# A change to a kernel

A Trainium2 kernel in raw Bass. Each change is traced through the code before it is run; then its result is given, and at the end why.

## The inputs

The reference program's inputs, by name, type and shape:

~~~text
x: float32 [16, 56, 56, 192]
L0_conv_ln1_w: float32 [192]
L0_conv_ln1_b: float32 [192]
L0_conv_qkv_w: float32 [192, 576]
L0_conv_qkv_b: float32 [576]
L0_conv_proj_w: float32 [192, 192]
L0_conv_proj_b: float32 [192]
L0_conv_ln2_w: float32 [192]
L0_conv_ln2_b: float32 [192]
L0_conv_mlp_w1: float32 [192, 768]
L0_conv_mlp_b1: float32 [768]
L0_conv_mlp_w2: float32 [768, 192]
L0_conv_mlp_b2: float32 [192]
L1_conv_x_proj_weight: float32 [4, 44, 192]
L1_conv_dt_projs_weight: float32 [4, 192, 12]
L1_conv_dt_projs_bias: float32 [4, 192]
L1_conv_A_logs: float32 [768, 16]
L1_conv_Ds: float32 [768]
L1_conv_ln_weight: float32 [192]
L1_conv_ln_bias: float32 [192]
~~~

## The kernel

This version passes the check below. Parts that the changes do not touch are left out, as marked.

~~~python
from contextlib import ExitStack
import concourse.bass as bass
from concourse import mybir
ALU = mybir.AluOpType
ACT = mybir.ActivationFunctionType
AX_X = mybir.AxisListType.X
F32 = mybir.dt.float32
BF16 = mybir.dt.bfloat16
C = 192
HC = C // 2
IMG = 56
L = IMG * IMG
WS, SHIFT, NH = 7, 3, 6
HD = C // NH
WT = WS * WS
UW = IMG // WS
UT = UW * WT
PT = 2 * WT
WP = 64
# ... lines 20 to 26 left out
NS = 16
RANK = 12
LN_EXP = "natural_log_exp_and_others"
TT = 2 * IMG
NT = L // TT
GT = 4
def hold(eng, sem, value, fence):
    eng.wait_ge(sem, value)
    eng.sem_inc(fence, 1)
def build_layer0(nc, io, xn, n_units):
    x_win, w_qkv, w_proj, w1, w2, cols0, cols1, b1c, pb, ident = io
    xrow = xn.rearrange("a p t -> (a p) t")
    with ExitStack() as ctx:
        sb = lambda name, shape, dt=F32: ctx.enter_context(nc.sbuf_tensor("a_" + name, shape, dt))
        sem = lambda name: ctx.enter_context(nc.semaphore(name))
        ps = ctx.enter_context(nc.psum_tensor("a_psum", [128, 8, 512], F32))
# ... lines 43 to 46 left out
        cols = sb("cols", [HC, 6])
# ... lines 48 to 50 left out
        id_sb = sb("id_sb", [128, 128])
# ... lines 52 to 82 left out
        x_in = [sem("a_x_in0"), sem("a_x_in1")]
        x1_out = [sem("a_x1_out0"), sem("a_x1_out1")]
        ready = sem("a_ready")
# ... lines 86 to 108 left out
        fence = sem("layer0_fence")
        block = ctx.enter_context(nc.Block())
        @block.sync
        def _(sp):
# ... lines 113 to 116 left out
            for dst, src in ((wp_sb[:], w_proj.rearrange("(a p) n -> p a n", a=2)),
# ... lines 118 to 120 left out
                sp.dma_start(dst, src).then_inc(w_in, 16)
            def load(u, par):
                src = x_win[bass.ds(u * UT, UT), :].rearrange("(t p) c -> p t c", p=PT)
                sp.dma_start(x_sb[:, par], src).then_inc(x_in[par], 16)
            def store(u, par):
                dst = xrow[:, bass.ds(u * UT + SHIFT * IMG, UT)]
                sp.dma_start(dst[0:128], x1T[:, par]).then_inc(x1_out[par], 16)
# ... lines 128 to 130 left out
                sp.dma_start(low[:, :, SHIFT:SHIFT + mid], lows[0:64]).then_inc(x1_out[par], 16)
                sp.dma_start(low[:, :, SHIFT + mid:IMG], lows[64:128, :, 0:end]).then_inc(x1_out[par], 16)
                sp.dma_start(low[:, :, 0:SHIFT], lows[64:128, :, end:mid]).then_inc(x1_out[par], 16)
# ... lines 134 to 152 left out
        def _(pool):
            pool.wait_ge(w_in, 16 * 13)
            def step(u, half, par, first, is_last):
                pool.wait_ge(x_in[par], 16 * half + 16)
                if not first:
                    pool.wait_ge(x2_done, 2 * u)
                nc.gpsimd.tensor_tensor(xpb[:], x_sb[:, par], pb_sb[:].unsqueeze(1).to_broadcast([PT, NPAIR, C]),
                                        ALU.add).then_inc(xpb_done, 1)
            units(pool, step, lambda *a: None)
        @block.vector
        def _(dve):
# ... lines 164 to 166 left out
            nc.vector.memset(eps_sb[:], LN_EPS).then_inc(ready, 1)
# ... lines 168 to 183 left out
            def norm1(u, half, par):
                dve.wait_ge(x_in[par], 16 * half + 16)
# ... lines 186 to 188 left out
            def front(u, q):
                n = NPAIR * u + q
                dve.wait_ge(s_full, n + 1)
                nc.vector.tensor_reduce(mx[:, q], scores(q), AX_X, ALU.max).then_inc(max_done, 1)
# ... lines 193 to 195 left out
            def back(u, q):
                n = NPAIR * u + q
                dve.wait_ge(exp_done, n + 1)
                nc.vector.tensor_reduce(sm[:, q], probs(q), AX_X, ALU.add).then_inc(sum_done, 1)
# ... lines 200 to 202 left out
                nc.vector.tensor_tensor(probs(q), probs(q), rs[:, q].unsqueeze(3).to_broadcast([128, 3, 2, WT]),
                                        ALU.mult).then_inc(prob_done, 1)
            norm1(0, 0, 0)
            def step(u, half, par, first, is_last):
# ... lines 207 to 215 left out
                for f in range(2):
                    for w in range(2):
                        for hh in range(2):
                            src = ps[WP * w:WP * w + WT, 2 + f, 0:2 * C].rearrange("p (e h c) -> p e h c", e=2, h=2)
# ... lines 220 to 236 left out
                for e in range(2):
                    dve.wait_ge(pj_full, 2 * u + e + 1)
                    nc.vector.tensor_tensor(x2[:, 2 * e:2 * e + 2, :], xpb[:, 2 * e:2 * e + 2, :],
                                            ps[0:PT, 6 + e, 0:2 * C].rearrange("p (t c) -> p t c", t=2),
                                            ALU.add).then_inc(x2_done, 1)
# ... lines 242 to 247 left out
        def _(act):
            act.wait_ge(w_in, 16 * 13)
            act.wait_ge(ready, 1)
# ... lines 251 to 276 left out
            def result(u, half, par):
                act.wait_ge(m2_full, 2 * u + 1)
                act.wait_ge(x1_out[par], 64 * half + 64)
                rows = x1T[:, par].rearrange("p (i c) -> p i c", i=WS)
# ... lines 281 to 295 left out
            def step(u, half, par, first, is_last):
                if not first:
                    rstd_of(1, u - 1)
                for e in range(4):
# ... lines 300 to 302 left out
                    nc.scalar.activation(qkT[:, e, :], ps[0:HC, 4 + e, 0:UT], ACT.Identity,
                                         bias=cols[:, QKB + e:QKB + e + 1]).then_inc(qk_evac, 1)
# ... lines 305 to 330 left out
        def _(pe):
            pe.wait_ge(w_in, 16 * 13)
            pe.wait_ge(ready, 1)
# ... lines 334 to 362 left out
            def mlp_out(u, a, third):
# ... lines 364 to 371 left out
                if third == 2:
                    if a == 0:
                        for t in range(NPAIR):
                            mm = pe.matmul(ps[:, 6, PT * t:PT * t + PT], x2[:, t, 0:128], id_sb[0:PT, 0:PT],
                                           start=False, stop=(t == NPAIR - 1))
                    else:
                        for t in (0, 2, 1, 3):
                            mm = pe.matmul(ps[part(t // 2), 7, PT * (t % 2):PT * (t % 2) + PT], x2[:, t, 128:C],
                                           id_sb[0:PT, 0:PT], start=False, stop=(t % 2 == 1))
# ... lines 381 to 395 left out
            def step(u, half, par, first, is_last):
                pe.wait_ge(xn_done, u + 1)
                for e in (0, 2):
                    for f in range(2):
                        if e and not first:
                            pe.wait_ge(x2_done, 2 * u - 1 + f)
                        pe.matmul(ps[0:HC, 4 + e + f, 0:UT], wqkv_sb[:, 0, HC * (e + f):HC * (e + f) + HC], xnT[:, 0, :, 0:WT],
                                  start=True, stop=False)
                    for f in range(2):
                        mm = pe.matmul(ps[0:HC, 4 + e + f, 0:UT], wqkv_sb[part(f), 1, HC * (e + f):HC * (e + f) + HC],
# ... lines 406 to 409 left out
                pair = lambda rows, a, e: xnT[rows, a, 2 * e:2 * e + 2, :].rearrange("p w k -> p (w k)")
                for e in (0, 2):
                    at = slice(C * (e // 2), C * (e // 2) + C)
                    for f in range(2):
                        pe.matmul(ps[:, 2 + f, at], pair(slice(0, 128), 0, e + f), wqkv_sb[:, 0, 2 * C:3 * C],
                                  start=True, stop=False)
                    for f in range(2):
                        mm = pe.matmul(ps[:, 2 + f, at], pair(part(f), 1, e + f), wqkv_sb[part(f), 1, 2 * C:3 * C],
# ... lines 418 to 431 left out
                for q in range(NPAIR + 1):
                    if q < NPAIR:
# ... lines 434 to 436 left out
                        hold(pe, prob_done, n + 1, fence)
                        for r in range(3):
                            mm = pe.transpose(ps[:, 2 + q % 2, 128 * r:128 * r + 128], prob[:, q, r].rearrange("p h k -> p (h k)"),
                                              id_sb[:, :])
# ... lines 441 to 443 left out
                    if q >= 1:
                        hold(pe, pt_evac, NPAIR * u + q, fence)
# ... lines 446 to 474 left out
CT = 784
HT = CT // 2
NCHK = L // CT
KC = 2 * C + 64
NPR = NS // 2
POOL_PAIRS = (3, 5, 7)
POOL_STEPS = (3, 5, 7, 11, 13, 15, 19, 23)
DVE_STEPS = tuple(s for s in range(3 * NPR) if s not in POOL_STEPS)
CLAMP = 20.0
def after(eng, sem, value):
    if not isinstance(value, int) or value > 0:
# ... lines 486 to 493 left out
def build_prep(nc, io, xn, dts, us, bcs, bps, n_img):
    xpr, dtwT, wbc, dtb = io
    xrow = xn.rearrange("a p t -> (a p) t")
    TILES, PAIRS = 6, NCHK
# ... lines 498 to 500 left out
    with ExitStack() as ctx:
        sb = lambda name, shape, dt=F32: ctx.enter_context(nc.sbuf_tensor("p_" + name, shape, dt))
        sem = lambda name: ctx.enter_context(nc.semaphore("p_" + name))
        ps = ctx.enter_context(nc.psum_tensor("p_psum", [128, 4, 1024], F32))
        slot = lambda k: ps[:, k % 2, :].rearrange("p (h z) -> p h z", h=2)[:, :, 0:HT]
        bank = lambda k, h: ps[:, k % 2, 512 * h:512 * h + HT]
        l_ps = lambda j: ps[:, 2 + j % 2, :].rearrange("p (h z) -> p h z", h=2)[:, :, 0:HT]
# ... lines 508 to 512 left out
        top = sb("top", [128, 1])
        xm = sb("xm", [128, 2, 3, L])
        xb = sb("xb", [128, 4, 2, HT])
        cap = sb("cap", [128, 2, 2, HT])
        e_t = sb("e_t", [128, 3, 2, HT])
        m_t = sb("m_t", [128, 2, 2, HT])
        dt_o = sb("dt_o", [128, 2, 3, 2, HT])
        u_o = sb("u_o", [128, 2, 3, CT])
        bc_o = sb("bc_o", [128, 2, 2, HT])
        rem = sb("rem", [128, CT])
        xt = sb("xt", [128, 2, 3, CT])
        parts = sb("parts", [128, 2, 3, CT], BF16)
        w_in, w_mm, w_done, consts = sem("w_in"), sem("w_mm"), sem("w_done"), sem("consts")
        x_in = [sem("x_in0"), sem("x_in1")]
# ... lines 527 to 535 left out
        fence = sem("fence")
        block = ctx.enter_context(nc.Block())
        def order(rows, par, k, o, c, h, n):
            if o == 0:
                return xm[rows, par, k, CT * c + HT * h:CT * c + HT * h + n]
            return xt[rows, c % 2, k, HT * h:HT * h + n]
# ... lines 542 to 559 left out
        def _(sp):
# ... lines 561 to 566 left out
            def load(b, par, which):
                top_rows = SHIFT * IMG
                for k, p0, p1, lo in which:
                    src = xrow[lo:lo + p1 - p0]
                    sp.dma_start(xm[p0:p1, par, k, top_rows:L],
                                 src[:, bass.ds(b * L + top_rows, L - top_rows)]).then_inc(x_in[par], 16)
                    sp.dma_start(xm[p0:p1, par, k, 0:top_rows], src[:, bass.ds(b * L + L, top_rows)]).then_inc(x_in[par], 16)
            def store(b, c):
                g = PAIRS * b + c
                t = slice(CT * c, CT * c + CT)
                for j in range(TILES):
                    o, k = j // 3, j % 3
                    rows = lambda dst: dst[bass.ds(2 * b + o, 1), 128 * k:128 * k + 128, t].rearrange("u p t -> p (u t)")
                    hold(sp, dt_done, TILES * g + j + 1, fence)
                    sp.dma_start(rows(dts), dt_o[:, o, k].rearrange("p h t -> p (h t)")).then_inc(dt_out[j], 16)
                    hold(sp, u_done, TILES * g + j + 1, fence)
                    sp.dma_start(rows(us), u_o[:, o, k]).then_inc(u_out[j], 16)
                hold(sp, bc_done, g + 1, fence)
                sp.dma_start(bcs[bass.ds(2 * b, 2), :, t].rearrange("u p t -> (u p) t"),
                             bc_o[:, c % 2].rearrange("p h t -> p (h t)")).then_inc(bc_out[c % 2], 16)
            def store_parts(b, c):
                g = PAIRS * b + c
                t = slice(CT * c, CT * c + CT)
                hold(sp, low_done, g + 1, fence)
                for o in range(2):
                    for d in range(2):
                        dst = bps[bass.ds(2 * b + o, 1), d, :, :, t].rearrange("u k n t -> n (u k) t")
                        at = 64 * o + 32 * d
                        sp.dma_start(dst, parts[at:at + NS, c % 2]).then_inc(bp_out[c % 2], 16)
            def body(b, par, last):
                for c in range(PAIRS):
                    if c == 0 and not (isinstance(b, int) and b == 0):
                        hold(sp, raw_full, PER_IMG * b, fence)
                        hold(sp, u_done, TILES * PAIRS * b, fence)
# ... lines 601 to 605 left out
                    elif not (isinstance(b, int) and b == 0):
# ... lines 607 to 618 left out
        def _(pe):
# ... lines 620 to 634 left out
            def body(b, par, last):
                pe.wait_ge(x_in[par], images_in(b, par))
                for k in range(PER_IMG):
# ... lines 638 to 641 left out
                    if j < TILES:
                        o, m0 = j // 3, 128 * (j % 3)
                        for h in range(2):
                            pe.matmul(bank(k, h), wk[:, o, 0, m0:m0 + 128], order(slice(0, 128), par, 0, o, c, h, HT),
                                      start=True, stop=False)
                        pe.matmul(bank(k, 0), wk[0:64, o, 1, m0:m0 + 128], order(slice(0, 64), par, 1, o, c, 0, HT),
                                  start=False, stop=True)
                        pe.matmul(bank(k, 1), wk[64:128, o, 2, m0:m0 + 128], order(slice(64, 128), par, 2, o, c, 1, HT),
                                  start=False, stop=True).then_inc(raw_full, 1)
                    else:
                        for h in range(2):
                            for o in range(2):
                                pe.matmul(bank(k, h)[64 * o:64 * o + 64, :], wk[:, o, 0, 2 * C:KC],
                                          order(slice(0, 128), par, 0, o, c, h, HT), start=True, stop=False)
                            for o in range(2):
                                mm = pe.matmul(bank(k, h)[64 * o:64 * o + 64, :], wk[0:64, o, 1, 2 * C:KC],
                                               order(slice(0, 64), par, 1, o, c, h, HT), start=False, stop=True)
# ... lines 659 to 661 left out
        def _(act):
# ... lines 663 to 677 left out
            def clamp(b, c, j):
# ... lines 679 to 681 left out
                nc.scalar.activation(cap[:, j % 2], xb[:, n_of(c, j) % 4], ACT.Relu, scale=-1.0,
                                     bias=top[:, 0:1]).then_inc(cap_done, 1)
            def grow(b, c, j):
# ... lines 685 to 687 left out
                nc.scalar.activation(e_t[:, j % 3], cap[:, j % 2], ACT.Exp, scale=-1.0,
                                     bias=top[:, 0:1]).then_inc(e_done, 1)
# ... lines 690 to 694 left out
            def body(b, par, last):
                for n in range(PER_CHUNK):
                    for piece, ahead in ((lift, 2), (grow, 1)):
                        at = step(b, n + ahead, last)
                        if at:
                            piece(*at)
                    logs(*step(b, n, last))
                    at = step(b, n + 2, last)
                    if at:
                        clamp(*at)
# ... lines 705 to 710 left out
        def _(dve):
            nc.vector.memset(one[:], 1.0)
            nc.vector.memset(top[:], CLAMP).then_inc(consts, 1)
# ... lines 714 to 722 left out
            def quad(b, c, j):
# ... lines 724 to 727 left out
                nc.vector.scalar_tensor_tensor(m_t[:, j % 2], e, -2.0, e, ALU.add, ALU.mult).then_inc(m_done, 1)
            def body(b, par, last):
                for c in range(PAIRS):
                    g = PAIRS * b + c
                    for j in range(TILES):
                        n, o = TILES * g + j, j // 3
                        l = l_ps(j)
                        at = step(b, n_of(c, j) + 1, last)
                        if at:
                            quad(*at)
                        dve.wait_ge(l_done, n + 1)
                        dve.wait_ge(m_done, n + 1)
                        nc.vector.scalar_tensor_tensor(l, m_t[:, j % 2], -0.5, l, ALU.mult, ALU.max).then_inc(p_done, 1)
# ... lines 741 to 749 left out
        def _(pool):
            def times_x(b, par, c, j):
# ... lines 752 to 755 left out
                nc.gpsimd.tensor_tensor(u_o[:, o, k, :], dt, order(slice(0, 128), par, k, o, c, 0, CT),
                                        ALU.mult).then_inc(u_done, 1)
            def turn(b, par, c, k):
                g = PAIRS * b + c
                if k == 0:
                    if c == 0:
                        hold(pool, x_in[par], images_in(b, par), fence)
                    if not (isinstance(g, int) and g < 2):
                        hold(pool, u_done, TILES * (g - 1), fence)
                        hold(pool, raw_full, PER * (g - 1), fence)
                cols = xm[:, par, k, :].rearrange("p (r w) -> p w r", r=IMG)[:, CT * c // IMG:CT * (c + 1) // IMG, :]
                nc.gpsimd.tensor_copy(xt[:, c % 2, k, :].rearrange("p (w r) -> p w r", r=IMG), cols).then_inc(turned, 1)
            def split(b, c, part):
# ... lines 769 to 771 left out
                if part == 0:
                    after(pool, bp_out[c % 2], 64 * (PAIRS // 2 * b + c // 2))
                    hold(pool, bc_done, g + 1, fence)
# ... lines 775 to 779 left out
                elif part == 2:
                    hold(pool, rem_done, g + 1, fence)
# ... lines 782 to 785 left out
            def body(b, par, last):
                pool.wait_ge(x_in[par], images_in(b, par))
                for c in range(PAIRS):
                    for j in range(TILES):
# ... lines 790 to 793 left out
                        elif not (isinstance(b, int) and b == 0):
                            times_x(b - 1, 1 - par, PAIRS - 1, TILES - 1)
                        if j in (0, 1, 3):
                            if c + 1 < PAIRS:
                                turn(b, par, c + 1, (0, 1, 3).index(j))
                            elif not last:
                                turn(b + 1, 1 - par, 0, (0, 1, 3).index(j))
                        if j in (1, 2, 3, 4):
                            if c:
                                split(b, c - 1, j - 1)
                            elif not (isinstance(b, int) and b == 0):
                                split(b - 1, PAIRS - 1, j - 1)
                if last:
                    times_x(b, par, PAIRS - 1, TILES - 1)
                    for part in range(4):
                        split(b, PAIRS - 1, part)
# ... lines 810 to 817 stand in the diff
    STEPS = 3 * NPR
    MULS = len(DVE_STEPS)
    RH, RP, RB, RG = 6, 8, 4, 2
    LEAD, LAG = 2, 6
    N_IN = 16 * 9
    with ExitStack() as ctx:
        sb = lambda name, shape, dt=F32: ctx.enter_context(nc.sbuf_tensor("c_" + name, shape, dt))
        sem = lambda name: ctx.enter_context(nc.semaphore("c_" + name))
        ps = ctx.enter_context(nc.psum_tensor("c_psum", [128, 4096], F32))
        b_ps = ps[:, 0:CT]
        cuts = ((0, 512), (512, CT))
        dA = lambda s: ps[:, 1024 + 1024 * (s % 2):1024 + 1024 * (s % 2) + CT + 2]
        data = slice(1, CT + 1)
        Y = lambda g: ps[:, 3072 + 512 * (g % 2):3072 + 512 * (g % 2) + HT]
        sel_f = sb("sel_f", [3 * NS, NPR, 128])
        sel = sb("sel", [3 * NS, NPR, 128], BF16)
        red = sb("red", [128, 64])
        same = sb("same", [128, 128])
        a_neg = sb("a_neg", [128, 4, STEPS])
        carry = sb("carry", [128, 2, STEPS])
        dt_u = sb("dt_u", [128, 2, 3, CT])
        u_u = sb("u_u", [128, 2, 3, CT])
        c_u = sb("c_u", [128, 2, NPR, CT])
        bp_u = sb("bp_u", [128, 2, len(POOL_PAIRS), CT])
        br_u = sb("br_u", [3 * NS, 2, CT], BF16)
        dbx = sb("dbx", [128, RB, CT + 2])
        dbp = sb("dbp", [128, RG, CT + 2])
# ... lines 845 to 851 stand in the diff
        prod_done, red_done, y_evac = sem("prod_done"), sem("red_done"), sem("y_evac")
        y_out = [sem(f"y_out{c}") for c in range(NCHK)]
        fence = sem("fence")
        block = ctx.enter_context(nc.Block())
        def opens(w):
            return w % (2 * NCHK) < NCHK
        def unit_of(w):
            o, c, d = w // (2 * NCHK), w // 2 % NCHK, w % 2
            return o, (c if d == 0 else NCHK - 1 - c), d
        @block.sync
        def _(sp):
            sp.dma_start(sel_f[:], sel_h).then_inc(const_in, 16)
# ... lines 864 to 869 stand in the diff
                at = bass.ds(2 * b + o, 1)
                for dst, src in ((dt_u, dts), (u_u, us)):
                    for h in range(2):
                        sp.dma_start(dst[64 * h:64 * h + 64, d],
                                     src[at, C * d:C * d + C, t].rearrange("u (q p) t -> p (u q) t", p=64)).then_inc(u_in[d], 16)
                sp.dma_start(br_u[:, d, :], bps[at, d, :, :, t].rearrange("u k n t -> (u k n) t")).then_inc(u_in[d], 16)
                rows = lambda lo: bcs[at, lo:lo + NS, t].rearrange("u (p z) t -> u z p t", z=2)
                for h in range(2):
                    sp.dma_start(bp_u[64 * h:64 * h + 64, d],
# ... lines 879 to 884 stand in the diff
                    return
                hold(sp, y_evac, 3 * v + 3, fence)
                for h in range(2):
                    t0 = CT * cc + HT * h
                    sp.dma_start(yrow[bass.ds(2 * b + o, 1), :, t0:t0 + HT].rearrange("u (q p) t -> p (u q) t", p=64),
                                 y_sb[64 * h:64 * h + 64, cc]).then_inc(y_out[cc], 16)
            def body(b, first, last):
                for w in range(WI):
# ... lines 893 to 898 stand in the diff
            load(0, 0)
            load(0, 1)
            images(sp, body, n_img)
            store(n_img - 1, WI - 1, NU - 1)
            for c in range(NCHK):
# ... lines 904 to 915 stand in the diff
                d = w % 2
                if s == 0:
                    pe.wait_ge(u_in[d], in_of(b, w))
                after(pe, mul_done, MULS * (WI * b + w) + DVE_STEPS.index(s))
                for n0, n1 in cuts:
                    mm = pe.matmul(b_ps[:, n0:n1], sel[:, s % NPR, :], br_u[:, d, n0:n1], start=True, stop=True)
                mm.then_inc(b_full, 1)
            def reduce(b, w, s):
                v, p, q = WI * b + w, s % NPR, s // NPR
                if p == 0:
# ... lines 926 to 931 stand in the diff
                                   start=(p == 0 and opens(w)), stop=(p == NPR - 1))
                mm.then_inc(red_done, 1)
            def body(b, first, last):
                for w in range(WI):
                    for s in range(STEPS):
                        if not (last and w == WI - 1 and s + LEAD >= STEPS):
# ... lines 938 to 940 left out
                        elif w:
                            reduce(b, w - 1, s - LAG + STEPS)
                        elif not first:
                            reduce(b - 1, WI - 1, s - LAG + STEPS)
            for s in range(LEAD):
                spread(0, 0, s)
            images(pe, body, n_img)
            for s in range(STEPS - LAG, STEPS):
# ... lines 949 to 955 stand in the diff
            nc.scalar.activation(a_neg[:], a_neg[:], ACT.Exp).then_inc(a_done, 1)
            act.wait_ge(a_done, 2)
            nc.scalar.activation(a_neg[:], a_neg[:], ACT.Copy, scale=-1.0).then_inc(a_done, 1)
            act.wait_ge(a_done, 3)
            def keep(d, v, m):
                col = CT if d == 0 else 1
                act.wait_ge(scan_done, STEPS * v + 3 * m + 3)
                nc.scalar.activation(carry[:, d, 3 * m:3 * m + 3], hs[:, 3 * (m % 2):3 * (m % 2) + 3, col],
                                     ACT.Copy).then_inc(carry_done, 1)
            def seed(b, w, s):
                if w % (2 * NCHK) < 2:
                    return
                d, v, col = w % 2, WI * b + w, (CT + 1) * (w % 2)
                if s in POOL_STEPS:
                    end = dbp[:, (len(POOL_STEPS) * w + POOL_STEPS.index(s)) % RG, col:col + 1]
                else:
                    end = dbx[:, (MULS * w + DVE_STEPS.index(s)) % RB, col:col + 1]
                if s % 3 == 0:
                    act.wait_ge(carry_done, NPR * (v - 2) + s // 3 + 1)
                nc.scalar.activation(end, carry[:, d, s:s + 1], ACT.Copy)
            def evacuate(b, w, q):
                v = WI * b + w
                o, cc, d = unit_of(w)
                act.wait_ge(red_done, STEPS * v + NPR * q + NPR)
                if q == 0 and opens(w):
                    after(act, y_out[cc], 32 * (2 * b + o))
                nc.scalar.activation(y_sb[:, cc, q, :], Y(3 * w + q), ACT.Copy).then_inc(y_evac, 1)
            def body(b, first, last):
                for w in range(WI):
                    o, cc, d = unit_of(w)
                    v, k = WI * b + w, o + 2 * d
                    act.wait_ge(u_in[d], in_of(b, w))
                    for s in range(STEPS):
                        n = STEPS * v + s
                        after(act, scan_done, n - 1)
                        nc.scalar.activation(dA(s)[:, data], dt_u[:, d, s // NPR, :], ACT.Exp,
                                             scale=a_neg[:, k, s:s + 1]).then_inc(exp_done, 1)
                        if not (last and w == WI - 1 and s + LEAD >= STEPS):
                            seed(*step(b, w, s + LEAD))
                        if s % 3 == 1:
                            if s > 1:
                                keep(d, v, s // 3 - 1)
                            elif not (first and w == 0):
                                keep(1 - d, v - 1, NPR - 1)
                        if s % NPR == 2:
                            q = s // NPR
# ... lines 1002 to 1007 left out
                if last:
                    keep(1, NU - 1, NPR - 1)
                    evacuate(b, WI - 1, 1)
                    evacuate(b, WI - 1, 2)
            images(act, body, n_img)
        @block.vector
        def _(dve):
            for s in range(2):
# ... lines 1016 to 1021 stand in the diff
                d, v, i = w % 2, WI * b + w, DVE_STEPS.index(s)
                m = MULS * v + i
                dve.wait_ge(b_full, m + 1)
                if s == 0:
                    dve.wait_ge(u_in[d], in_of(b, w))
                if not (isinstance(v, int) and v == 0 and i < RB):
                    bv, bs = (v, DVE_STEPS[i - RB]) if i >= RB else (v - 1, DVE_STEPS[i - RB])
                    dve.wait_ge(scan_done, STEPS * bv + bs + 1)
                nc.vector.tensor_tensor(dbx[:, (MULS * w + i) % RB, data], u_u[:, d, s // NPR, :], b_ps, ALU.mult).then_inc(mul_done, 1)
            def scan(b, w, s):
                o, cc, d = unit_of(w)
                v = WI * b + w
                n = STEPS * v + s
                opens_order = w % (2 * NCHK) < 2
                if d == 0:
                    way = data if opens_order else slice(0, CT + 1)
                else:
                    way = slice(CT if opens_order else CT + 1, 0, -1)
                dve.wait_ge(exp_done, n + 1)
                if s in POOL_STEPS:
                    i = POOL_STEPS.index(s)
                    dve.wait_ge(bp_done, len(POOL_STEPS) * v + i + 1)
                    added = dbp[:, (len(POOL_STEPS) * w + i) % RG, way]
                else:
                    i = DVE_STEPS.index(s)
# ... lines 1047 to 1049 left out
                if s % 3 == 0:
                    after(dve, carry_done, NPR * v + s // 3 - 1)
                nc.vector.tensor_tensor_scan(hs[:, s % RH, way], dA(s)[:, way], added, 0.0,
                                             ALU.mult, ALU.add).then_inc(scan_done, 1)
            def body(b, first, last):
                for w in range(WI):
                    for s in range(STEPS):
                        scan(b, w, s)
                        if not (last and w == WI - 1 and s + LEAD >= STEPS):
# ... lines 1059 to 1063 left out
        def _(pool):
            def times_b(b, w, i):
# ... lines 1066 to 1068 left out
                if not (isinstance(v, int) and v == 0 and i < RG):
                    bv, bs = (v, POOL_STEPS[i - RG]) if i >= RG else (v - 1, POOL_STEPS[i - RG])
                    pool.wait_ge(scan_done, STEPS * bv + bs + 1)
                nc.gpsimd.tensor_tensor(dbp[:, (len(POOL_STEPS) * w + i) % RG, data], u_u[:, d, s // NPR, :],
                                        bp_u[:, d, POOL_PAIRS.index(s % NPR), :], ALU.mult).then_inc(bp_done, 1)
            def body(b, first, last):
                for w in range(WI):
                    v, d = WI * b + w, w % 2
                    pool.wait_ge(u_in[d], in_of(b, w))
                    for s in range(0, STEPS, 2):
                        n = STEPS * v + s
                        pool.wait_ge(scan_done, n + 2)
                        after(pool, red_done, n - RP + 2)
                        nc.gpsimd.tensor_tensor(pr[:, s % RP:s % RP + 2, :], hs[:, s % RH:s % RH + 2, data],
                                                c_u[:, d, s % NPR:s % NPR + 2, :], ALU.mult).then_inc(prod_done, 2)
                        if s + 7 in POOL_STEPS:
                            times_b(b, w, POOL_STEPS.index(s + 7))
                        elif s + 7 - STEPS in POOL_STEPS:
                            i = POOL_STEPS.index(s + 7 - STEPS)
                            if w + 1 < WI:
                                times_b(b, w + 1, i)
                            elif not last:
                                times_b(b + 1, 0, i)
# ... lines 1092 to 1109 stand in the diff
        eps_sb = sb("eps_sb", [TT, 1])
        stats = sb("stats", [TT, 2, GT, 6])
        mv = sb("mv", [TT, NGRP, GT, 2])
        lnv = sb("lnv", [TT, NGRP, GT])
        rstd = sb("rstd", [TT, NGRP, GT])
        ob = sb("ob", [TT, NGRP, GT * C])
# ... lines 1116 to 1126 stand in the diff
        SUMS = (2, 5)
        def halves(eng, body):
            body(0, 0, min(n_img - 1, 2))
            if n_img > 4:
                with eng.Fori(0, n_img // 2 - 2) as i:
                    body(2 * i + 1, 1, 2)
                    body(2 * i + 2, 0, 2)
            if n_img > 2:
                body(n_img - 3, 1, 2)
                body(n_img - 2, 0, 1)
# ... lines 1137 to 1156 stand in the diff
                    elif not (isinstance(b, int) and b == 0):
                        store(b - 1, NGRP - 1)
                if not left:
                    store(b, NGRP - 1)
            def store(b, g):
                sp.wait_ge(o_done, NGRP * b + g + 1)
                dst = out[bass.ds(b, 1), TT * GT * g:TT * GT * (g + 1), :].rearrange("u (p t) c -> p (u t c)", p=TT)
                sp.dma_start(dst, ob[:, g]).then_inc(o_out[g], 16)
            load(0, 0)
# ... lines 1166 to 1188 stand in the diff
                o = ob[:, g].rearrange("p (t c) -> p t c", t=GT)
                nc.gpsimd.tensor_tensor(o, o, b_sb[:].unsqueeze(1).to_broadcast([TT, GT, C]), ALU.add).then_inc(o_done, 1)
            def body(b, par, left):
                for g in range(NGRP):
                    if g >= 1:
# ... lines 1194 to 1216 stand in the diff
                    n = NGRP * b + g
                    dve.wait_ge(t_full, n + 1)
                    for t in range(GT):
                        ins = nc.vector.bn_stats(stats[:, g % 2, t], tile_ps(g, t))
                    ins.then_inc(st_done, 1)
                    if g == 0 and not first:
                        dve.wait_ge(rs_done, NGRP * b)
                    hold(dve, st_done, n + 1, fence)
# ... lines 1225 to 1227 left out
                def centre(g):
                    dve.wait_ge(o_out[g], 16 * b + 16)
                    dve.wait_ge(ag_done, NGRP * b + g + 1)
                    for t in range(GT):
                        ins = nc.vector.scalar_tensor_tensor(ob[:, g, C * t:C * t + C], tile_ps(g, t), mv[:, g, t, 0:1],
                                                             w_sb[:], ALU.subtract, ALU.mult)
                    ins.then_inc(nm_done, 1)
                for g in range(NGRP):
# ... lines 1236 to 1246 stand in the diff
            act.wait_ge(ready, 1)
            nc.scalar.preload_act_table_set(LN_EXP)
            def root(b, g, first):
                n = NGRP * b + g
                act.wait_ge(ag_done, n + 1)
                nc.scalar.activation(lnv[:, g], mv[:, g, :, 1], ACT.Ln, bias=eps_sb[:, 0:1]).then_inc(ln_done, 1)
                act.wait_ge(ln_done, n + 1)
                nc.scalar.activation(rstd[:, g], lnv[:, g], ACT.Exp, scale=-0.5).then_inc(rs_done, 1)
            def scale(b, g):
                n = NGRP * b + g
# ... lines 1257 to 1262 left out
            def body(b, par, left):
                first = isinstance(b, int) and b == 0
                for g in range(NGRP):
                    if g >= 1:
                        scale(b, g - 1)
                    elif not first:
                        scale(b - 1, NGRP - 1)
                    root(b, g, first)
                if not left:
                    scale(b, NGRP - 1)
# ... lines 1273 to 1281 stand in the diff
                        pe.wait_ge(nm_done, n - 3)
                    elif not (isinstance(b, int) and b == 0):
                        pe.wait_ge(nm_done, n - (2 if g < 3 else 6))
                    for t in range(GT):
                        for a in range(2):
                            tok = slice(TT * GT * g + t, TT * GT * (g + 1), GT)
                            mm = pe.transpose(tile_ps(g, t)[:, HC * a:HC * a + HC], yf[:, par, a, tok], id_sb[:])
                    mm.then_inc(t_full, 1)
            halves(pe, body)
def build(nc, ins, out, n_img):
    n_units = n_img * UW
    xn = nc.dram_tensor("scr_x", (2, HC, n_img * L + SHIFT * IMG), F32, kind="Internal").ap()
    dts = nc.dram_tensor("scr_dt", (2 * n_img, 2 * C, L), F32, kind="Internal").ap()
    us = nc.dram_tensor("scr_u", (2 * n_img, 2 * C, L), F32, kind="Internal").ap()
    bcs = nc.dram_tensor("scr_bc", (2 * n_img, 64, L), F32, kind="Internal").ap()
    bps = nc.dram_tensor("scr_bp", (2 * n_img, 2, 3, NS, L), BF16, kind="Internal").ap()
    ysc = nc.dram_tensor("scr_y", (2 * n_img, 2, HC, L), F32, kind="Internal").ap()
    i = ins
# ... lines 1300 to 1307 stand in the diff
    x = g("x")
    n_img = x.shape[0]
    xw = np.roll(x, (-SHIFT, -SHIFT), axis=(1, 2)).reshape(n_img, UW, WS, UW, WS, C).transpose(0, 1, 3, 2, 4, 5)
    halves = lambda v: v.reshape(-1, HC).T
    cols0 = halves(g("L0_conv_qkv_b"))
    twice = lambda v: np.stack([v[0:128], np.concatenate([v[128:C]] * 2)], axis=1)
    cols1 = np.concatenate([twice(g("L0_conv_" + n)) for n in ("ln1_w", "ln1_b", "ln2_w", "ln2_b", "mlp_b2")], axis=1)
    xp, dtw, dtb = g("L1_conv_x_proj_weight"), g("L1_conv_dt_projs_weight"), g("L1_conv_dt_projs_bias")
    eye = np.eye(128, dtype=np.float32)
    wbc = np.zeros((2, 128, 2, 2, 2 * NS), np.float32)
    bc_in = xp[:, RANK:].reshape(2, 2, 2 * NS, C).transpose(3, 1, 0, 2)
    wbc[0] = bc_in[0:128]
    wbc[1, 0:64] = bc_in[128:C]
    sel = np.zeros((NS, NS // 2, 2, 64), np.float32)
    for n in range(NS):
        sel[n, n // 2, n % 2] = 1
    red = np.concatenate([np.eye(64, dtype=np.float32)] * 2)
    return {
        "x_win": xw.reshape(-1, C),
        "qkv_w": g("L0_conv_qkv_w"), "proj_w": g("L0_conv_proj_w"), "w1": g("L0_conv_mlp_w1"), "w2": g("L0_conv_mlp_w2"),
        "cols0": cols0, "cols1": cols1, "b1c": g("L0_conv_mlp_b1").reshape(MC, 128).T, "proj_b": g("L0_conv_proj_b"), "ident": eye,
        "xpr": xp[:, :RANK].transpose(1, 0, 2), "dtwT": dtw.transpose(2, 0, 1),
        "wbc": wbc.transpose(1, 2, 0, 3, 4).reshape(128, 2, 2, 4 * NS),
# ... lines 1331 to 1337 stand in the diff
    import numpy as np
    ins = {n: nc.dram_tensor(f"in_{n}", a.shape, mybir.dt.from_np(a.dtype), kind="ExternalInput").ap()
           for n, a in arrays.items()}
    out = nc.dram_tensor("out", (n_img, L, C), F32, kind="ExternalOutput").ap()
    build(nc, ins, out, n_img)
def kernel(**inputs):
    import numpy as np
    from concourse import bacc
    from concourse.bass_utils import run_bass_kernel_spmd
    arrays = {n: np.ascontiguousarray(a) for n, a in lay_out(inputs).items()}
    n_img = np.asarray(inputs["x"]).shape[0]
# ... lines 1349 to 1351 left out
    return r.results[0]["out"].reshape(n_img, IMG, IMG, C)
~~~

## The check

Each version is built for the chip and then run in the instruction-level simulator with its race detector on. The run must end, and the outputs must be finite and agree with the reference within bounds. A version can fail by a data race, a semaphore race, a deadlock, NaN or inf, wrong values, a read of memory that it has not written, or a refusal by the build. The simulator fills memory that was never written with NaN and refuses most reads of bytes that still belong to an earlier tile.

## Change 1, to the kernel above

~~~diff
--- before.py
+++ after.py
@@ -810,8 +810,9 @@
             for k in range(3):
                 turn(0, 0, 0, k)
             halves(pool, body)
-def build_scan(nc, io, dts, us, bcs, bps, ysc, n_img):
-    sel_h, red_h, alog_h, ident = io
+def build_scan(nc, io, xn, dts, us, bcs, bps, ysc, n_img):
+    sel_h, red_h, alog_h, ident, ds_h = io
+    xrow = xn.rearrange("a p t -> (a p) t")
     yrow = ysc.rearrange("s a p t -> s (a p) t")
     WI = 4 * NCHK
     NU = n_img * WI
@@ -845,7 +846,12 @@
         hs = sb("hs", [128, RH, CT + 2])
         pr = sb("pr", [128, RP, CT])
         y_sb = sb("y_sb", [128, NCHK, 3, HT])
+        x_t = sb("x_t", [128, 3, HT])
+        ds_sb = sb("ds_sb", [128, 3, 4])
+        dsum = sb("dsum", [128, 3])
+        dx_w = sb("dx_w", [128, 3, 128])
         const_in, a_done, ends_done = sem("const_in"), sem("a_done"), sem("ends_done")
+        x_in, ds_done, dx_done = sem("x_in"), sem("ds_done"), sem("dx_done")
         u_in = [sem("u_in0"), sem("u_in1")]
         b_full, mul_done, bp_done = sem("b_full"), sem("mul_done"), sem("bp_done")
         exp_done, scan_done, carry_done = sem("exp_done"), sem("scan_done"), sem("carry_done")
@@ -864,6 +870,7 @@
             sp.dma_start(red[:], red_h).then_inc(const_in, 16)
             sp.dma_start(a_neg[:], alog_h).then_inc(const_in, 16)
             sp.dma_start(same[:], ident).then_inc(const_in, 16)
+            sp.dma_start(ds_sb[:], ds_h).then_inc(const_in, 16)
             def load(b, w):
                 o, cc, d = unit_of(w)
                 t = slice(CT * cc, CT * cc + CT)
@@ -879,6 +886,16 @@
                                  rows(32 * d)[:, h, POOL_PAIRS[0]::2, :].to_broadcast([64, 3, CT])).then_inc(u_in[d], 16)
                     sp.dma_start(c_u[64 * h:64 * h + 64, d],
                                  rows(32 * d + NS)[:, h].to_broadcast([64, NPR, CT])).then_inc(u_in[d], 16)
+            def load_x(b, w, v):
+                cc = unit_of(w)[1]
+                if not (isinstance(v, int) and v == NCHK):
+                    hold(sp, red_done, STEPS * (v - 1) + 2 * NPR + 1, fence)
+                top = SHIFT * IMG
+                for h in range(2):
+                    lo = CT * cc + HT * h
+                    for t0, t1, at in (((0, top, L), (top, HT, top)) if lo == 0 else ((0, HT, lo),)):
+                        sp.dma_start(x_t[64 * h:64 * h + 64, :, t0:t1],
+                                     xrow[:, bass.ds(b * L + at, t1 - t0)].rearrange("(q p) t -> p q t", p=64)).then_inc(x_in, 16)
             def store(b, w, v):
                 o, cc, d = unit_of(w)
                 if opens(w):
@@ -893,6 +910,8 @@
                     v = WI * b + w
                     if not (first and w == 0):
                         hold(sp, prod_done, STEPS * v, fence)
+                        if unit_of(w)[0] == 0 and not opens(w):
+                            load_x(b, w, v)
                         if w + 1 < WI or not last:
                             load(b + (w + 1) // WI, (w + 1) % WI)
                         store(b - (w == 0), (w - 1) % WI, v - 1)
@@ -904,12 +923,15 @@
                 sp.wait_ge(y_out[c], 64 * n_img)
         def step(b, w, s):
             return (b, w, s) if s < STEPS else (b, w + 1, s - STEPS) if w + 1 < WI else (b + 1, 0, s - STEPS)
+        def x_of(b, w):
+            return 16 * 9 * b + {4: 32, 5: 64, 6: 96, 7: 144}[w]
         def in_of(b, w):
             return N_IN * (WI // 2 * b + w // 2) + N_IN
         @block.tensor
         def _(pe):
-            pe.wait_ge(const_in, 64)
+            pe.wait_ge(const_in, 80)
             pe.wait_ge(a_done, 3)
+            pe.wait_ge(dx_done, 3)
             def spread(b, w, s):
                 if s in POOL_STEPS:
                     return
@@ -926,6 +948,10 @@
                     after(pe, y_evac, 3 * v + q - 1)
                     if not opens(w):
                         pe.matmul(Y(3 * w + q), same[:], y_sb[:, unit_of(w)[1], q, :], start=True, stop=False)
+                        if unit_of(w)[0] == 0:
+                            if q == 0:
+                                pe.wait_ge(x_in, x_of(b, w))
+                            pe.matmul(Y(3 * w + q), dx_w[:, q, :], x_t[:, q, :], start=False, stop=False)
                 pe.wait_ge(prod_done, STEPS * v + s + 1)
                 for h in range(2):
                     mm = pe.matmul(Y(3 * w + q)[64 * h:64 * h + 64, :], red[:], pr[:, s % RP, HT * h:HT * h + HT],
@@ -949,7 +975,7 @@
                 reduce(n_img - 1, WI - 1, s)
         @block.scalar
         def _(act):
-            act.wait_ge(const_in, 64)
+            act.wait_ge(const_in, 80)
             act.wait_ge(ends_done, 2)
             nc.scalar.preload_act_table_set(LN_EXP)
             nc.scalar.activation(sel[:], sel_f[:], ACT.Copy).then_inc(a_done, 1)
@@ -1016,6 +1042,11 @@
                 nc.vector.memset(dA(s)[:, 0:1], 0.0)
                 nc.vector.memset(dA(s)[:, CT + 1:CT + 2], 0.0).then_inc(ends_done, 1)
             dve.wait_ge(ends_done, 2)
+            dve.wait_ge(const_in, 80)
+            nc.vector.tensor_reduce(dsum[:], ds_sb[:], AX_X, ALU.add).then_inc(ds_done, 1)
+            dve.wait_ge(ds_done, 1)
+            for q in range(3):
+                nc.vector.tensor_scalar(dx_w[:, q, :], same[:], dsum[:, q:q + 1], None, ALU.mult).then_inc(dx_done, 1)
             def times_b(b, w, s):
                 if s in POOL_STEPS:
                     return
@@ -1092,18 +1123,15 @@
             times_b(0, 0, 0)
             times_b(0, 0, 1)
             images(pool, body, n_img)
-def build_output(nc, io, xn, ysc, out, n_img):
-    ds_h, lnw, lnb, ident = io
+def build_output(nc, io, ysc, out, n_img):
+    lnw, lnb, ident = io
     NGRP = NT // GT
     with ExitStack() as ctx:
         sb = lambda name, shape, dt=F32: ctx.enter_context(nc.sbuf_tensor("d_" + name, shape, dt))
         sem = lambda name: ctx.enter_context(nc.semaphore(name))
         ps = ctx.enter_context(nc.psum_tensor("d_psum", [TT, 8, 512], F32))
         yin = sb("yin", [HC, 2, 2, L])
-        x_in = sb("x_in", [HC, 2, L])
         yf = sb("yf", [HC, 2, 2, L])
-        ds_sb = sb("ds_sb", [HC, 2, 4])
-        dsum = sb("dsum", [HC, 2])
         w_sb = sb("w_sb", [TT, C])
         b_sb = sb("b_sb", [TT, C])
         id_sb = sb("id_sb", [HC, HC])
@@ -1116,11 +1144,13 @@
         c_in = sem("d_c_in")
         y_in = [sem("d_y_in0"), sem("d_y_in1")]
         ready = sem("d_ready")
-        dx_done, yf_done = sem("d_dx"), sem("d_yf")
+        yf_done = [sem("d_yf0"), sem("d_yf1")]
         t_full, st_done, ag_done = sem("d_t_full"), sem("d_st"), sem("d_ag")
         ln_done, rs_done, nm_done = sem("d_ln"), sem("d_rs"), sem("d_nm")
         sc_done, o_done = sem("d_sc"), sem("d_o")
         o_out = [sem(f"d_o_out{g}") for g in range(NGRP)]
+        rows = lambda t: t.rearrange("p (h w) -> p h w", h=IMG)
+        cols = lambda t: t.rearrange("p (w h) -> p h w", h=IMG)
         tile_ps = lambda g, t: ps[:, 2 * (g % 4) + t // 2, C * (t % 2):C * (t % 2) + C]
         fence = sem("output_fence")
         block = ctx.enter_context(nc.Block())
@@ -1137,20 +1167,17 @@
             body(n_img - 1, 1, 0)
         @block.sync
         def _(sp):
-            for dst, src in ((ds_sb[:], ds_h), (id_sb[:], ident[0:HC, 0:HC]),
+            for dst, src in ((id_sb[:], ident[0:HC, 0:HC]),
                              (w_sb[:], lnw.unsqueeze(0).to_broadcast([TT, C])),
                              (b_sb[:], lnb.unsqueeze(0).to_broadcast([TT, C]))):
                 sp.dma_start(dst, src).then_inc(c_in, 16)
             def load(b, a):
                 sp.dma_start(yin[:, a], ysc[bass.ds(2 * b, 2), a].rearrange("u p t -> p u t")).then_inc(y_in[a], 16)
-                top = SHIFT * IMG
-                sp.dma_start(x_in[:, a, top:L], xn[a, :, bass.ds(b * L + top, L - top)]).then_inc(y_in[a], 16)
-                sp.dma_start(x_in[:, a, 0:top], xn[a, :, bass.ds(b * L + L, top)]).then_inc(y_in[a], 16)
             def body(b, par, left):
                 for g in range(NGRP):
                     if left > 1 and g in SUMS:
                         a = SUMS.index(g)
-                        sp.wait_ge(yf_done, 2 * b + a + 3)
+                        sp.wait_ge(yf_done[a], b + 2)
                         load(b + 2, a)
                     if g >= 1:
                         store(b, g - 1)
@@ -1166,23 +1193,21 @@
             load(0, 1)
             if n_img > 1:
                 for a in range(2):
-                    sp.wait_ge(yf_done, a + 1)
+                    sp.wait_ge(yf_done[a], 1)
                     load(1, a)
             halves(sp, body)
             for g in range(NGRP):
                 sp.wait_ge(o_out[g], 16 * n_img + 16)
         @block.gpsimd
         def _(pool):
-            pool.wait_ge(c_in, 64)
+            pool.wait_ge(c_in, 48)
             for g in range(NGRP):
                 pool.sem_inc(o_out[g], 16)
-            def total(b, par, a):
-                if a == 0 and not (isinstance(b, int) and b < 2):
+            def total(b, par):
+                if not (isinstance(b, int) and b < 2):
                     pool.wait_ge(t_full, NGRP * b - NGRP)
-                pool.wait_ge(dx_done, 2 * b + a + 1)
-                rows = lambda t: t.rearrange("p (h w) -> p h w", h=IMG)
-                nc.gpsimd.tensor_tensor(rows(yf[:, par, a]), rows(yin[:, a, 0]), yin[:, a, 1].rearrange("p (w h) -> p h w", h=IMG),
-                                        ALU.add).then_inc(yf_done, 1)
+                pool.wait_ge(y_in[0], 16 * b + 16)
+                nc.gpsimd.tensor_tensor(rows(yf[:, par, 0]), rows(yin[:, 0, 0]), cols(yin[:, 0, 1]), ALU.add).then_inc(yf_done[0], 1)
             def shift(b, g):
                 n = NGRP * b + g
                 pool.wait_ge(sc_done, n + 1)
@@ -1194,23 +1219,21 @@
                         shift(b, g - 1)
                     elif not (isinstance(b, int) and b == 0):
                         shift(b - 1, NGRP - 1)
-                    if left and g in SUMS:
-                        total(b + 1, 1 - par, SUMS.index(g))
+                    if left and g == SUMS[0]:
+                        total(b + 1, 1 - par)
                 if not left:
                     shift(b, NGRP - 1)
-            total(0, 0, 0)
-            total(0, 0, 1)
+            total(0, 0)
             halves(pool, body)
         @block.vector
         def _(dve):
             nc.vector.memset(eps_sb[:], LN_EPS).then_inc(ready, 1)
-            dve.wait_ge(c_in, 64)
-            nc.vector.tensor_reduce(dsum[:], ds_sb[:], AX_X, ALU.add).then_inc(ready, 1)
-            dve.wait_ge(ready, 2)
-            def with_x(b, a):
-                dve.wait_ge(y_in[a], 48 * b + 48)
-                nc.vector.scalar_tensor_tensor(yin[:, a, 0], x_in[:, a], dsum[:, a:a + 1], yin[:, a, 0],
-                                               ALU.mult, ALU.add).then_inc(dx_done, 1)
+            dve.wait_ge(c_in, 48)
+            def total(b, par):
+                if not (isinstance(b, int) and b < 2):
+                    dve.wait_ge(t_full, NGRP * b - NGRP)
+                dve.wait_ge(y_in[1], 16 * b + 16)
+                nc.vector.tensor_tensor(rows(yf[:, par, 1]), rows(yin[:, 1, 0]), cols(yin[:, 1, 1]), ALU.add).then_inc(yf_done[1], 1)
             def body(b, par, left):
                 first = isinstance(b, int) and b == 0
                 def stat(g):
@@ -1236,11 +1259,10 @@
                     stat(g)
                     if g:
                         centre(g - 1)
-                    if left and g in SUMS:
-                        with_x(b + 1, SUMS.index(g))
+                    if left and g == SUMS[1]:
+                        total(b + 1, 1 - par)
                 centre(NGRP - 1)
-            with_x(0, 0)
-            with_x(0, 1)
+            total(0, 0)
             halves(dve, body)
         @block.scalar
         def _(act):
@@ -1273,9 +1295,10 @@
             halves(act, body)
         @block.tensor
         def _(pe):
-            pe.wait_ge(c_in, 64)
+            pe.wait_ge(c_in, 48)
             def body(b, par, left):
-                pe.wait_ge(yf_done, 2 * b + 2)
+                for a in range(2):
+                    pe.wait_ge(yf_done[a], b + 1)
                 for g in range(NGRP):
                     n = NGRP * b + g
                     if g >= 4:
@@ -1300,8 +1323,8 @@
     build_layer0(nc, (i["x_win"], i["qkv_w"], i["proj_w"], i["w1"], i["w2"], i["cols0"], i["cols1"], i["b1c"], i["proj_b"],
                       i["ident"]), xn, n_units)
     build_prep(nc, (i["xpr"], i["dtwT"], i["wbc"], i["dtb"]), xn, dts, us, bcs, bps, n_img)
-    build_scan(nc, (i["sel"], i["red"], i["a_log"], i["ident"]), dts, us, bcs, bps, ysc, n_img)
-    build_output(nc, (i["ds"], i["ln_w"], i["ln_b"], i["ident"]), xn, ysc, out, n_img)
+    build_scan(nc, (i["sel"], i["red"], i["a_log"], i["ident"], i["ds"]), xn, dts, us, bcs, bps, ysc, n_img)
+    build_output(nc, (i["ln_w"], i["ln_b"], i["ident"]), ysc, out, n_img)
 def lay_out(inputs):
     import numpy as np
     g = lambda n: np.asarray(inputs[n])
@@ -1331,7 +1354,7 @@
         "dtb": dtb.reshape(2, 2, C).transpose(1, 0, 2).reshape(2, 3, 128).transpose(2, 0, 1),
         "a_log": g("L1_conv_A_logs").reshape(4, 3, 64, NS // 2, 2).transpose(4, 2, 0, 1, 3).reshape(128, 4, 3 * NS // 2),
         "sel": np.concatenate([sel.reshape(NS, NS // 2, 128)] * 3), "red": red,
-        "ds": g("L1_conv_Ds").reshape(4, 2, HC).transpose(2, 1, 0),
+        "ds": np.concatenate([g("L1_conv_Ds").reshape(4, 3, 64).transpose(2, 1, 0)] * 2),
         "ln_w": g("L1_conv_ln_weight"), "ln_b": g("L1_conv_ln_bias"),
     }
 def program(nc, arrays, n_img):
~~~

### Trace

1. Hunks in order.
- `build_scan` signature: takes `xn` and `ds_h`, adds the view `xrow`.
- Scan buffers: `x_t`, `ds_sb`, `dsum`, `dx_w`; semaphores `x_in`, `ds_done`, `dx_done`.
- Scan SP: a fifth constant DMA, `load_x`, and its call in `body`.
- Scan PE: `x_of`, waits `const_in` 80 and `dx_done` 3, one extra matmul per q into `Y`.
- Scan ACT: `const_in` 80.
- Scan DVE: reduce into `dsum`, three `tensor_scalar` into `dx_w`.
- `build_output`: drops `x_in`, `ds_sb`, `dsum`, `dx_done`; `yf_done` becomes a list; `rows` and `cols` are shared lambdas.
- Output SP: three constants, one DMA per load, waits on `yf_done[a]`.
- Output Pool sums a=0 only; output DVE sums a=1 in place of `with_x`.
- Output PE waits on both `yf_done`. `build` and `lay_out`: arguments and the `ds` layout.

2. Scan space, bytes per partition. Constants: 4096+2048+256+512+384+192 = 7488. `dt_u` and `u_u` 37632, `c_u` 50176, `bp_u` 18816, `br_u` 3136, `dbx` 12576, `dbp` 6288, `hs` 18864, `pr` 25088, `y_sb` 18816. The old total is 198880. New: `x_t` 4704, `ds_sb` 48, `dsum` 12, `dx_w` 1536, so 205180. The Trainium skill's SBUF page gives about 208 KiB usable, 212992. About 7.6 KiB remain, so it fits.

3. Constants. SP issues `sel_f`, `red`, `a_neg`, `same`, `ds_sb`: five DMAs, 80. ACT, PE and DVE all wait for 80, which no subset of increments can meet. DVE reduces `ds_sb` [128,3,4] to [128,3], waits `ds_done` 1, then multiplies `same` by `dsum[:, q:q+1]`. The vector page says a same-engine statistic used as a scalar needs a semaphore, and that wait is present. PE waits `dx_done` 3 before any matmul. Does DVE need PE before that point? It needs `ends_done` from its own memsets and the DMAs only, so there is no cycle.

4. `load_x` calls. NCHK is 4 and WI is 16. With `unit_of(w)[0] == 0 and not opens(w)`, w is 4, 5, 6, 7. The chunks are cc=2, 1, 3, 0, each once. For cc 2, 1, 3 there are two DMAs, 32. For cc=0, h=0 gives two pieces and h=1 one, 48. Running totals are 32, 64, 96, 144, which match `x_of` and its `16 * 9 * b`.

5. Bounds and content. top=168, HT=392. For cc=0, h=0: columns 0:168 from `b * L + L`, columns 168:392 from `b * L + 168`. This is the same wrap as the `xm` load in `build_prep`. The last image ends at `n_img * L + 168`, exactly the width of `scr_x`. All other starts are at least 392, past the wrap. Both halves of `x_t` are filled for all 392 columns, so no NaN is read. `scr_x` was written by the first block, which `build_prep` already consumed.

6. Can `load_x` overwrite `x_t` while PE reads it? At w=5, v=5: hold `red_done` 24*4+17 = 113. That is reduce of v=4, s=16, so p=0 and q=2. PE issues `dx_w[:, 2]` with `x_t[:, 2]` before that reduction's matmuls, and the tensor page states that MATMULs complete in program order. The last read is over. At v=4 with b=0 there is no earlier reader. At b=1, w=4, v=20: red_done 24*19+17, well past w=7 of image 0. The same hold follows PE's wait on the previous `x_of`, so two groups are never in flight on `x_in` together.

7. Does the new hold close a cycle? SP in iteration v first holds `prod_done` 24v. The reduction s=16 of v-1 is issued at PE's s=22 of unit v-1, after `spread` of unit v, s=0. That spread needs `u_in` of unit v, loaded in SP's iteration v-1, and `mul_done` for unit v-1. Neither needs SP's iteration v. PE waits for `x_in` at its s=6 of unit v. SP issues `load_x` before `load` and before `store`, whose `y_evac` is met after red_done 24v at PE's s=5. Order holds: no cycle.

8. PSUM accumulation. `Y` sits at 3072 or 3584, a bank each, 392 of 512 columns. `same` has start=True, the new matmul has start=False, stop=False, and the half reductions have start false because `opens(w)` is false. The first write clears and sets the bits in all four quadrants, and the rest add. The operands are [128,128] and [128,392] fp32. The wait on `x_in` sits inside an open group, but nothing else writes this bank meanwhile. The bank's reuse is still gated by `after(pe, y_evac, 3 * v + q - 1)`, ahead of the `same` matmul.

9. Do rows agree? The reduction writes partition 64h+p for channel 64q+p and time half h. `xrow` rearranged "(q p) t -> p q t" with p=64 goes to `x_t[64h+p, q]`, columns of half h. `ds` is reshape(4,3,64).transpose(2,1,0), stacked twice to [128,3,4]; `dsum` sums the four directions. The diagonal `dx_w` multiplies each channel by its own sum. Only o=0 gets it, the row-major order where the old code added it to `yin[:, a, 0]`. Each chunk gets it once, on its second visit, before it is stored. Values agree.

10. Output constants and loads. Three DMAs give 48, and Pool, DVE and PE wait for 48. `ready` now reaches 1, which ACT's `ready` 1 accepts; the DVE wait for 2 went with its second increment. `load` is one DMA per a, and both totals wait `16 * b + 16`.

11. Output buffers. `yin[:, a]` is single. SP waits `yf_done[a]` b+2 before `load(b + 2, a)`: totals 0 to b+1 are finished, including the last read. The prologue waits for 1 before `load(1, a)`. Each `yf_done` has a single incrementing engine, so no mixed count arises. `yf[:, par]` was last read by image b-2. Both totals wait `t_full` 7b-7, exactly the groups of images 0 to b-2. PE waits `yf_done[a]` b+1 for both.

12. Deadlock in the output block. In body b, DVE calls `total(b+1)` at g=5, after stat(5) and centre(4). It needs `load(b+1, 1)`, issued in SP's body b-1 at g=5 once total(b) had run in DVE's body b-1. Centre(4) needs `o_out[4]` from SP's body b-1, issued right after that load. PE's g=5 needs nm_done n-3 = 7b+2, centre(1), already issued. Pool at g=2 runs shift(1) and then total(b+1); SP's store of group 1 comes after its g=2 wait, which the total releases. For n_img=1 no second load exists and left is 0. No cycle.

13. Legality. DVE's `tensor_tensor` takes two SBUF inputs both starting at partition 0, so the differing-quadrant hang does not apply. Its output is [96,56,56] with "p (w h) -> p h w" on one input, the form Pool used. Pool touches SBUF only. Left-out lines in this block cannot be checked for stale names; no printed line uses `dx_done` or `dsum` any more.

14. Weighing. No fault was found. The riskiest access is the single-buffered `x_t`, rewritten each unit. `hold(sp, red_done, STEPS * (v - 1) + 2 * NPR + 1, fence)` closes it against its last reader, and `x_of` matches the uneven DMA counts. The forecast is a pass.

Verdict before the run: it passes the check (chance of passing: 88 in 100).

### Result

The version passed the check. It also gave the right result on a Trainium2 chip.

## Why change 1 passed

A near version failed with a data race:

~~~text
RaceCondition: Single-core race (core 0)
WRITE(c_x_t) without proper synchronization with prior op READ(c_x_t) which is PE instruction #26260, but this WRITE is only synchronized with PE instructions through #26258. The current op is SDMA packets on HWDGE queue of SP (qSPDynamicHW) engines 0,1,2,3,4,5,6,7,8,9,10,11,12,13,14,15 (#1935 on engine 0).
Prior Instruction I-9905 :  PE Matmult out=[dt.float32@c_psum_set+3072:[[4096, 128], [1, 392]]] in=[dt.float32@c_x_t_set+784:[[1176, 128], [1, 392]], dt.float32@c_dx_w_set+256:[[384, 128], [1, 128]]] start_tensor_calc=False stop_tensor_calc=False tile_size=(128, 128) tile_position=(0, 0) 
[cut]
~~~

From that version to this one:

~~~diff
--- before.py
+++ after.py
@@ -889,5 +889,5 @@
             def load_x(b, w, v):
                 cc = unit_of(w)[1]
-                if v > 2 * NCHK - 1 if isinstance(v, int) else True:
+                if not (isinstance(v, int) and v == NCHK):
                     hold(sp, red_done, STEPS * (v - 1) + 2 * NPR + 1, fence)
                 top = SHIFT * IMG
~~~

The change could most easily have broken at `x_t`, a single buffer that `load_x` rewrites for w=5, 6 and 7 while PE may still read it. `hold(sp, red_done, STEPS * (v - 1) + 2 * NPR + 1, fence)` keeps it right. At v=5 it asks for 113, the reduction of v=4, s=16, which PE issues after the matmul on `x_t[:, 2, :]`. The Trainium skill's tensor page says matmuls complete in program order, so the last read is over.

The near version tested `v > 2 * NCHK - 1`, that is v > 7, so integer v=5, 6 and 7 got no hold. There SP had only `hold(sp, prod_done, STEPS * v, fence)`. Pool's last product of v=4 (s=22) waits for `red_done` 118-8+2 = 112, one short of 113.

The message fits: the unprotected read is at `c_x_t_set+784` with `c_dx_w_set+256`, which is q=2, and its output at 3072 needs an even 3w+2, so w=4 or 6. The racing write is then likely the load for v=5 or v=7. The present condition exempts only v=4, which has no earlier reader of `x_t`. The rule, from the message and the code: a DMA write needs a wait that covers the last PE read.

The trace in hindsight. The forecast was right. Step 6 decided it, with 24*4+17 = 113 and q=2 as the last reader; it did not note that `prod_done` alone already gives 112. One false phrase: step 14 calls `x_t` "rewritten each unit"; it is rewritten only at w=4 to 7, four of 16 units per image. The space total of 205180 bytes, the 32, 64, 96, 144 counts and the `yf_done` values recount correctly. Steps 6, 7 and 12 rest partly on left-out PE and DVE lines. The pass settles the doubts about cycles, space and values; the chip's right result is a separate run.

To carry over. When a change adds a DMA into a single buffer that PE reads, check that the wait covers the last matmul reading it, for every early iteration the guard exempts; a wait through a neighbouring pipeline stage can fall one reduction short.
